# A change to a kernel

A Trainium2 kernel in Tile. Each change is traced through the code before it is run; then its result is given, and at the end why.

## The inputs

From the reference program:

~~~python
kernel_name = 'mk_adj_preln_d2_adj_512_86c548'
def setup_inputs(seed: int = 0):
    np.random.seed(seed)
    _w = jnp.asarray
    def _rec_inputs():
        import jax
        import jax.numpy as jnp
        _gk = jax.random.key(seed)
        x = -0.0003929 + 0.9999 * jax.random.normal(jax.random.fold_in(_gk, 1), (32, 512, 512), jnp.float32)
        _w = (1.0 + jnp.arange(512, dtype=jnp.float32)) ** -0.5
        _w = _w / _w.mean()
        _pij = jnp.clip(0.0078125 * _w[:, None] * _w[None, :], 0.0, 1.0)
        _a = jax.random.uniform(jax.random.fold_in(_gk, 2), (512, 512)) < _pij
        _a = jnp.logical_or(_a, jnp.eye(512, dtype=bool))
        _af = _a.astype(jnp.float32)
        _af = _af * jax.random.uniform(jax.random.fold_in(_gk, 3), (512, 512), jnp.float32, 0.05, 1)
        adj = _af
        return x, adj
    x, adj = _rec_inputs()
    def _L0_gnn_setup():
        import jax, jax.numpy as jnp
        import numpy as np
        B, N, D, O = (8, 4096, 512, 512)
        key = jax.random.key(seed)
        k1, k2, k3, k4 = jax.random.split(key, 4)
        x = jax.random.normal(k1, (B, N, D), dtype=jnp.float32)
        adj = jax.random.uniform(k2, (N, N), dtype=jnp.float32)
        weight = jax.random.normal(k3, (D, O), dtype=jnp.float32) * 0.02
        bias = jax.random.normal(k4, (O,), dtype=jnp.float32) * 0.02
        return {'x': x, 'adj': adj, 'weight': weight, 'bias': bias}
    _L0_gnn_all = _L0_gnn_setup()
    _L0_gnn_in = {k: v for k, v in _L0_gnn_all.items() if k in ('weight', 'bias', )}
    del _L0_gnn_all
    def _L1_gnn_setup():
        import jax, jax.numpy as jnp
        import numpy as np
        B, N, D, H = (4, 2048, 512, 8)
        HD = D // H
        key = jax.random.key(seed)
        ks = jax.random.split(key, 10)
        x = jax.random.normal(ks[0], (B, N, D), dtype=jnp.float32)
        adj = (jax.random.uniform(ks[1], (N, N)) < 0.1).astype(jnp.float32)
        s = 1.0 / np.sqrt(D)
        Wq = jax.random.normal(ks[2], (D, D), dtype=jnp.float32) * s
        Wk = jax.random.normal(ks[3], (D, D), dtype=jnp.float32) * s
        Wv = jax.random.normal(ks[4], (D, D), dtype=jnp.float32) * s
        Wo = jax.random.normal(ks[5], (D, D), dtype=jnp.float32) * s
        bq = jnp.zeros((D,), jnp.float32)
        bk = jnp.zeros((D,), jnp.float32)
        bv = jnp.zeros((D,), jnp.float32)
        bo = jnp.zeros((D,), jnp.float32)
        return {'x': x, 'adj': adj, 'Wq': Wq, 'bq': bq, 'Wk': Wk, 'bk': bk, 'Wv': Wv, 'bv': bv, 'Wo': Wo, 'bo': bo}
    _L1_gnn_all = _L1_gnn_setup()
    _L1_gnn_in = {k: v for k, v in _L1_gnn_all.items() if k in ('Wq', 'bq', 'Wk', 'bk', 'Wv', 'bv', 'Wo', 'bo', )}
    del _L1_gnn_all
    return {
        "x": x,
        "adj": adj,
        "L0_gnn_weight": _L0_gnn_in["weight"],
        "L0_gnn_bias": _L0_gnn_in["bias"],
        "L1_gnn_Wq": _L1_gnn_in["Wq"],
        "L1_gnn_bq": _L1_gnn_in["bq"],
        "L1_gnn_Wk": _L1_gnn_in["Wk"],
        "L1_gnn_bk": _L1_gnn_in["bk"],
        "L1_gnn_Wv": _L1_gnn_in["Wv"],
        "L1_gnn_bv": _L1_gnn_in["bv"],
        "L1_gnn_Wo": _L1_gnn_in["Wo"],
        "L1_gnn_bo": _L1_gnn_in["bo"],
    }
~~~

## The kernel

This version passes the check below. Parts that the changes do not touch are left out, as marked.

~~~python
from contextlib import ExitStack
import concourse.bass as bass
import concourse.tile as tile
from concourse import mybir
from concourse.masks import make_identity
from concourse._compat import with_exitstack
F32 = mybir.dt.float32
I32 = mybir.dt.int32
U32 = mybir.dt.uint32
AF = mybir.ActivationFunctionType
ALU = mybir.AluOpType
AX = mybir.AxisListType
PSUM = bass.MemoryType.PSUM
DRAM = bass.MemoryType.DRAM
P = 128
# ... lines 16 to 22 stand in the diff
    B, N, D = x.shape
    C = N // P
    DC = D // P
    keep = ctx.enter_context(tc.tile_pool(name="keep", bufs=1))
    def big(name):
        return keep.tile([P, C, N], F32, name=name)
    xs, hs = [big(f"x{i}") for i in range(5)], [big(f"h0_{i}") for i in range(2)]
# ... lines 30 to 36 stand in the diff
    idx = keep.tile([P, C, 8], U32, name="idx")
    flag = keep.tile([1, 1], I32, name="flag")
    ident = keep.tile([P, P], F32, name="ident")
# ... lines 40 to 62 stand in the diff
            nc.sync.dma_start(t, rows(w, 0, C))
        make_identity(nc, ident)
        nc.gpsimd.memset(ones, 1.0)
# ... lines 66 to 72 stand in the diff
            pts = [ps_l.tile([P, C, P], F32, name=f"pt{m}") for m in range(C)]
            for c in range(C):
                for m in range(C):
                    nc.tensor.transpose(pts[m][:, c, :], t[:, c, m * P:(m + 1) * P], ident)
                if c % 2 == 1:
                    yield
            for m in range(C):
                engines[m](dst[:, m, :], pts[m].rearrange("p c q -> p (c q)"))
            yield
# ... lines 82 to 98 stand in the diff
                nc.tensor.matmul(ps, wvT[:, j, i * P:(i + 1) * P], wo_s[:, j, :], start=(j == 0), stop=(j == DC - 1))
            if i == 0:
                next(flips)
                peaks(0)
                peaks(1)
            if i == 1:
                next(flips)
# ... lines 106 to 111 stand in the diff
                norms[1].power()
            nc.scalar.copy(wvo[:, i, :].rearrange("p (c q e) -> p q c e", q=4, c=4),
                           ps.rearrange("p (q c e) -> p q c e", q=4, c=4))
            if i == 1:
                next(flips)
                norms[0].relu(0)
                norms[0].relu(1)
                peaks(2)
                norms[1].offset()
                peaks(3)
            if i == 2:
                norms[1].relu(0)
                norms[1].relu(1)
        both = look.tile([P, N], F32, name="both")
        nc.vector.tensor_add(both, sel[:, 0, :], sel[:, 1, :])
        for c in range(2, C):
            nc.vector.tensor_add(both, both, sel[:, c, :])
        gap = look.tile([P, C], F32, name="gap")
        nc.vector.tensor_sub(gap, top[:, :, 0], top[:, :, 1])
        least = look.tile([P, 1], F32, name="least")
        nc.vector.tensor_reduce(least, gap, AX.X, ALU.min)
        for i in range(4):
            sum_b(nc, adjT_s, adjT, i)
# ... lines 135 to 189 stand in the diff
    b11, b12, b21, b22 = blk(t, 0, 0, half), blk(t, 0, 1, half), blk(t, 1, 0, half), blk(t, 1, 1, half)
    if i == 0:
        nc.vector.tensor_sub(s[:, 0], b12, b11)
    elif i == 1:
        nc.vector.tensor_sub(s[:, 1], b22, s[:, 0])
    elif i == 2:
        nc.vector.tensor_sub(s[:, 2], b22, b12)
    else:
        nc.vector.tensor_sub(s[:, 3], b21, s[:, 1])
class Norm:
    def __init__(self, nc, small, mhalf, src, dst, chunks):
        self.nc, self.small, self.mhalf = nc, small, mhalf
        self.src, self.dst, self.chunks = src, dst, chunks
        n = len(chunks)
        self.mv = small.tile([P, n, nc.vector.BN_AGGR_DIM], F32, name="mv")
        self.rstd = small.tile([P, n], F32, name="rstd")
        self.off = small.tile([P, n], F32, name="off")
    def stats(self, i):
        st = self.small.tile([P, self.nc.vector.BN_STATS_DIM], F32, name="st")
        self.nc.vector.bn_stats(st, self.src[:, self.chunks[i], :])
        self.nc.vector.bn_aggr(self.mv[:, i, :], st)
    def power(self):
        n = len(self.chunks)
        ve = self.small.tile([P, n], F32, name="ve")
        self.nc.vector.tensor_scalar_add(ve, self.mv[:, :, 1], EPS)
        self.nc.gpsimd.tensor_tensor(self.rstd, ve, self.mhalf[:, 0:n], ALU.pow)
    def offset(self):
        self.nc.vector.scalar_tensor_tensor(self.off, self.mv[:, :, 0], -1.0, self.rstd, op0=ALU.mult, op1=ALU.mult)
    def relu(self, i, blocks=False):
        c = self.chunks[i]
        dst, src = self.dst[:, c, :], self.src[:, c, :]
        if blocks:
            dst = dst.rearrange("p (q c e) -> p c q e", q=4, c=4)
            src = src.rearrange("p (c q e) -> p c q e", q=4, c=4)
# ... lines 224 to 236 stand in the diff
    small = ctx.enter_context(tc.tile_pool(name="small", bufs=4))
    ps_m = ctx.enter_context(tc.tile_pool(name="ps_m", bufs=6, space=PSUM))
    ps_t = ctx.enter_context(tc.tile_pool(name="ps_t", bufs=2, space=PSUM))
    dram = ctx.enter_context(tc.tile_pool(name="dram", bufs=3, space=DRAM))
    X, H0 = {0: xs[0], 1: xs[1]}, {0: hs[0], 1: hs[1]}
    PUT, H0S, H1, HS, HC, HT, HTS, Z, ZT, ZR = {}, {}, {}, {}, {}, {}, {}, {}, {}, {}
    def load_x(b):
        X[b] = xs[b % 5]
        for c in range(C):
            nc.sync.dma_start(X[b][:, c, :], x[b, c * P:(c + 1) * P, :])
    def sum_a(s, t, i):
        a11, a12, a21, a22 = blk(t, 0, 0), blk(t, 1, 0), blk(t, 0, 1), blk(t, 1, 1)
        if i == 0:
            nc.vector.tensor_add(s[:, 0], a21, a22)
        elif i == 1:
            nc.vector.tensor_sub(s[:, 1], s[:, 0], a11)
        elif i == 2:
# ... lines 254 to 267 stand in the diff
            elif piece == "p5":
                v = bank = ps_m.tile([P, 2, HALF], F32, name="mm")
                gemm(v, sa[:, 0], sb[:, 0], True)
            elif piece == "u2":
                bank = u
                gemm(u, sa[:, 1], sb[:, 1], False)
            elif piece == "c11":
                w = bank = ps_m.tile([P, 2, HALF], F32, name="mm")
                gemm(w, blk(a, 1, 0), blk(bt, 1, 0, half), True)
            elif piece == "c22":
                bank = u
                gemm(u, sa[:, 2], sb[:, 2], False)
            elif piece == "c12":
                bank = v
                gemm(v, sa[:, 3], blk(bt, 1, 1, half), False)
            else:
                bank = u
                gemm(u, blk(a, 1, 1), sb[:, 3], False)
            meanwhile = yield
            for f in meanwhile or ():
                f()
            take(piece, bank[:, :, 0:half])
    PLACE = {"p1": (0, 0), "p5": (1, 1), "u2": (0, 1), "c11": (0, 0), "c22": (1, 1), "c12": (0, 1), "c21": (1, 0)}
    def take_new(t):
        def take(piece, bank):
            dst = blk(t, *PLACE[piece])
            if piece in ("c11", "c22", "c12"):
                nc.vector.tensor_add(dst, bank, dst)
            else:
                nc.scalar.copy(dst, bank)
        return take
    def take_z(t):
        def take(piece, bank):
            i, k = PLACE[piece]
            dst = blk(t, i, k, WIDE)
            if piece in ("c11", "c22", "c12"):
                nc.vector.tensor_add(dst, bank, dst)
            else:
                for m in range(2):
                    nc.scalar.activation(dst[:, m, :], bank[:, m, :], AF.Identity,
                                         bias=cvo_c[:, 2 * i + m:2 * i + m + 1])
        return take
    def take_onto(t):
        def take(piece, bank):
            dst = blk(t, *PLACE[piece])
# ... lines 313 to 332 stand in the diff
    gap = num.tile([P, 1], F32, name="gap")
    def number_rows():
        counts = ps_t.tile([P, DC, P], F32, name="pt")
        nc.tensor.matmul(counts[:, 1, 0:C], upper, used, start=True, stop=True)
        nc.tensor.matmul(counts[:, 2, 0:1], upper, ones[:, 0:1], start=True, stop=True)
        nc.vector.tensor_add(pos, counts[:, 1, 0:C], before[:, 0:C])
        for m in range(C):
            nc.vector.tensor_scalar(other[:, m:m + 1], counts[:, 2, 0:1], float(m * P), before[:, C:C + 1],
                                    op0=ALU.add, op1=ALU.add)
        nc.vector.tensor_sub(other, other, pos)
        nc.vector.tensor_sub(pos, pos, other)
        nc.vector.tensor_mul(pos, pos, used)
        nc.vector.tensor_add(pos, pos, other)
        nc.vector.tensor_copy(dest, pos)
    def places():
        table = dram.tile([N, 1], I32, name="table", bufs=1)
        nc.sync.dma_start(table.rearrange("(c p) o -> p (c o)", p=P), dest)
        return table
    def look_up(table):
        for c in range(C):
            nc.gpsimd.indirect_dma_start(
                out=place[:, c:c + 1], out_offset=None, in_=table,
                in_offset=bass.IndirectOffsetOnAxis(ap=idx[:, c, 0:1], axis=0))
    def norm(src, dst, chunks):
        return Norm(nc, small, mhalf, src, dst, chunks)
    def ln0(b):
        H0[b] = hs[b % 2]
        return norm(X[b], H0[b], range(C))
    def add_b0(b, c):
        nc.vector.tensor_add(X[b][:, c, :], X[b][:, c, :], b0_r)
    def h0_sum(b, i):
        if i == 0:
            H0S[b] = work.tile([P, 4, 2, HALF], F32, name="h0s")
        sum_a(H0S[b], H0[b], i)
    def yT_sum(b, i):
        sum_a(yTs, yT, i)
# ... lines 369 to 376 stand in the diff
            bank = ps_m.tile([P, D], F32, name="mm")
            for d in range(DC):
                nc.tensor.matmul(bank, yT[:, d, c * P:(c + 1) * P], w0_s[:, d, :], start=(d == 0), stop=(d == DC - 1))
            for f in (yield) or ():
                f()
            nc.vector.tensor_add(X[b][:, c, :], bank, X[b][:, c, :])
    def put_h(b, c):
        if c == 0:
            HS[b] = dram.tile([N, D], F32, name="hs")
# ... lines 386 to 388 left out
        for i in range(c, c + 2):
            stored = nc.gpsimd.indirect_dma_start(
                out=HS[b], out_offset=bass.IndirectOffsetOnAxis(ap=dest[:, i:i + 1], axis=0),
                in_=H1[b][:, i, :], in_offset=None)
            nc.gpsimd.memset(gap, 0.0)
            for other_rows in PUT.setdefault(b, []):
                tc.declare_no_dep(stored.ins, other_rows.ins, reason="other rows")
            PUT[b].append(stored)
    def get_h(b):
        HC[b] = work.tile([P, S, P], F32, name="hc")
        rows = HS[b].rearrange("(s j) (q f) -> q j s f", j=32, q=4)
        for q in range(4):
            load = nc.sync.dma_start(HC[b][32 * q:32 * q + 32, :, :], rows[q][:, 0:S, :])
            for stored in PUT[b]:
                tc.add_manual_dep(load.ins, stored.ins.name, mybir.DependencyInfo(
                    mybir.DependencyClass.Sync, mybir.DependencyReason.DATA), reason="all rows")
    def get_all(b):
        for c in range(C):
            nc.gpsimd.indirect_dma_start(
                out=hs[0][:, c, :], out_offset=None, in_=HS[b],
                in_offset=bass.IndirectOffsetOnAxis(ap=idx[:, c, 0:1], axis=0))
    def transpose_all(r):
        pt = ps_t.tile([P, DC, P], F32, name="pt")
        for d in range(DC):
            nc.tensor.transpose(pt[:, d, :], hs[0][:, r, d * P:(d + 1) * P], ident)
        nc.scalar.copy(hs[1][:, :, r * P:(r + 1) * P], pt)
    def add_cvo(b, c):
        nc.vector.tensor_add(X[b][:, c, :], X[b][:, c, :], cvo)
    def layer1_rows(b):
        for r in range(C):
            bank = ps_m.tile([P, D], F32, name="mm")
            for d in range(DC):
# ... lines 421 to 431 stand in the diff
        s0, s1 = 4 * r, min(4 * r + 4, S)
        nc.vector.transpose(HT[b][:, :, 32 * s0:32 * s1].rearrange("p c (s j) -> p s c j", j=32),
                            HC[b][:, s0:s1, :].rearrange("p s (c e) -> p s c e", c=4))
    def hT_sum(b, i):
        if i == 0:
# ... lines 437 to 443 stand in the diff
            Z[b] = dram.tile([32 * S, D], F32, name="z")
            ZR[b] = work.tile([P, S, P], F32, name="hc" if b == B - 2 else "zr")
        nc.vector.transpose(ZR[b][:, s0:s1, :].rearrange("p s (c e) -> p s c e", c=4),
# ... lines 447 to 453 stand in the diff
            nc.gpsimd.indirect_dma_start(
                out=X[b][:, c, :], out_offset=None, in_=Z[b],
                in_offset=bass.IndirectOffsetOnAxis(ap=place[:, c:c + 1], axis=0), compute_op=ALU.add)
    late_z = {B - 3: sel, B - 2: yT}
    def fetch(b):
        for c in range(C):
            nc.gpsimd.indirect_dma_start(
                out=late_z[b][:, c, :], out_offset=None, in_=Z[b],
                in_offset=bass.IndirectOffsetOnAxis(ap=place[:, c:c + 1], axis=0))
    def add_z(b, c, eng):
        nc.vector.tensor_add(X[b][:, c, :], late_z[b][:, c, :], X[b][:, c, :])
        eng.dma_start(out[b, c * P:(c + 1) * P, :], X[b][:, c, :])
    def store(b):
        for c in range(C):
            nc.sync.dma_start(out[b, c * P:(c + 1) * P, :], X[b][:, c, :])
# ... lines 469 to 471 left out
                for f in todo:
                    f()
            return
        next(steps)
        for todo in work_by_step:
            try:
                steps.send(todo)
            except StopIteration:
                return
# ... lines 481 to 487 stand in the diff
                if 0 <= batch < B:
                    todo[step].append(lambda: f(batch, *args))
            put(b - 2, 15 if b == B - 1 else 1, fetch if b > B - 2 else finish)
            if b < 2:
                put(b + 2, 2 * b, load_x)
            if b > 0:
                put(b + 3, 15, load_x)
            for i, step in enumerate((0, 1, 2, 3) if b != 1 else (1, 2, 3, 4)):
                put(b + 1, step, h0_sum, i)
            put(b - 2, 14 if b == B - 1 else 0, put_z, 0, 6)
            if b == B - 1:
# ... lines 499 to 507 stand in the diff
                H1[b] = work.tile([P, C, D], F32, name="h1")
                halves = [norm(X[b], H1[b], [0, 1]), norm(X[b], H1[b], [2, 3])]
            put(b, 6 if b > 0 else 2, lambda b: halves[0].stats(0))
            put(b, 6 if b > 0 else 2, lambda b: halves[0].stats(1))
            put(b, 6 if b > 0 else 2, lambda b: halves[0].power())
            put(b, 7 if b > 0 else 3, lambda b: halves[1].stats(0))
            put(b, 7 if b > 0 else 3, lambda b: halves[0].offset())
            put(b, 8 if b > 0 else 7, lambda b: halves[0].relu(0, b < B - 1))
            put(b, 8 if b > 0 else 7, lambda b: halves[1].stats(1))
            put(b, 8 if b > 0 else 7, lambda b: halves[1].power())
            put(b, 9 if b > 0 else 7, lambda b: halves[0].relu(1, b < B - 1))
            put(b, 9, put_h, 0)
            put(b, 9 if b > 0 else 8, lambda b: halves[1].offset())
            put(b, 10 if b > 0 else 9, lambda b: halves[1].relu(0, b < B - 1))
            put(b, 10, lambda b: halves[1].relu(1, b < B - 1))
# ... lines 523 to 531 left out
            for i, step in enumerate((12, 13, 13, 14) if b in (1, B - 1) else (11, 11, 12, 12) if b < B else ()):
                put(b - 1, step, hT_sum, i)
            for i, step in enumerate((13, 13, 13, 14) if b in (0, B - 2) else (14, 15, 16, 18)):
                put(b + 1, step, yT_sum, i)
            if b < B and b != B - 2:
                put(b - 1, 20, put_z, 6, S)
            ahead = []
            put(b + 2, 8, lambda b: ahead.append(ln0(b)))
            for c, step in enumerate((9, 10, 13, 13) if b > 0 else (8, 9, 10, 11)):
                put(b + 2, step, lambda b, c: ahead[0].stats(c), c)
            put(b + 2, 14 if b > 0 else 11, lambda b: ahead[0].power())
            put(b + 2, 17 if b > 0 else 12, lambda b: ahead[0].offset())
            for c, step in enumerate((17, 18, 19, 20) if b > 0 else (12, 13, 14, 14)):
# ... lines 545 to 563 stand in the diff
        layer1_rows(B - 1)
@with_exitstack
def general_path(ctx: ExitStack, tc: tile.TileContext, x, adj, wq, bq, wk, bk, wv, bv, wo, bo, out, kept):
    nc = tc.nc
    B, N, D = x.shape
    H = D // HD
    C = N // P
    DC = D // P
    assert N == 512 and D == 512 and DC == H // 2
    xs, hs, adjT, yT, w0_s, mask, wv_s, wo_s, h1s, b0_r, ident = (
        kept[k] for k in ("xs", "hs", "adjT", "yT", "w0_s", "sel", "wv_s", "wo_s", "wvo", "b0_r", "ident"))
    consts = ctx.enter_context(tc.tile_pool(name="consts", bufs=1))
    work = ctx.enter_context(tc.tile_pool(name="work", bufs=2))
    small = ctx.enter_context(tc.tile_pool(name="small", bufs=5))
    ps_s = ctx.enter_context(tc.tile_pool(name="ps_s", bufs=4, space=PSUM))
    ps_t = ctx.enter_context(tc.tile_pool(name="ps_t", bufs=2, space=PSUM))
    ps_m = ctx.enter_context(tc.tile_pool(name="ps_m", bufs=2, space=PSUM))
    X = {}
    def load_x(b):
        X[b] = xs[b % 3]
        for c in range(C):
            nc.sync.dma_start(X[b][:, c, :], x[b, c * P:(c + 1) * P, :])
    def load_w(w, name):
        t = kept[name].rearrange("p a b n -> p a (b n)")
        nc.sync.dma_start(t, w.rearrange("(c p) o -> p c o", p=P))
        return t
    def load_row(v, name):
        t = consts.tile([P, D], F32, name=name)
        nc.gpsimd.dma_start(t, bass.AP(tensor=v.tensor, offset=v.offset, ap=[[0, P], [1, D]]))
        return t
    def load_col(v, name):
        t = consts.tile([P, DC], F32, name=name)
# ... lines 596 to 598 left out
    nc.scalar.dma_start(mask, adj.rearrange("(c p) m -> p c m", p=P))
    wq_s, bq_c = load_w(wq, "adjT_s"), load_col(bq, "bq_c")
    wk_s, bk_c = load_w(wk, "w0_t"), load_col(bk, "bk_c")
    bv_r, bo_r = load_row(bv, "bv_r"), load_row(bo, "bo_r")
    mhalf = consts.tile([P, 1], F32, name="mhalf")
    nc.gpsimd.memset(mhalf, -0.5)
    for c in range(C):
        nc.vector.tensor_scalar(mask[:, c, :], mask[:, c, :], 1.0, NEG, op0=ALU.subtract, op1=ALU.mult)
    def norm_relu(src, dst):
        st = small.tile([P, nc.vector.BN_STATS_DIM], F32, name="st")
        nc.vector.bn_stats(st, src)
        mv = small.tile([P, nc.vector.BN_AGGR_DIM], F32, name="mv")
        nc.vector.bn_aggr(mv, st)
        ve = small.tile([P, 1], F32, name="ve")
        nc.vector.tensor_scalar_add(ve, mv[:, 1:2], EPS)
        rstd = small.tile([P, 1], F32, name="rstd")
        nc.gpsimd.tensor_tensor(rstd, ve, mhalf, ALU.pow)
        nc.vector.tensor_scalar(dst, src, mv[:, 0:1], 0.0, op0=ALU.subtract, op1=ALU.max)
        nc.scalar.activation(dst, dst, AF.Copy, scale=rstd)
    H0, YT, H1, H1T, Q, K, V, OT = {}, {}, {}, {}, {}, {}, {}, {}
    def ln0(b, c):
        if c == 0:
            H0[b] = hs[0]
        norm_relu(X[b][:, c, :], H0[b][:, c, :])
        nc.gpsimd.tensor_add(X[b][:, c, :], X[b][:, c, :], b0_r)
    def aggregate(b, d):
        if d == 0:
            YT[b] = hs[1]
        ps = ps_m.tile([P, N], F32, name="mm")
        for m in range(C):
            nc.tensor.matmul(ps, H0[b][:, m, d * P:(d + 1) * P], adjT[:, m, :], start=(m == 0), stop=(m == C - 1))
        nc.scalar.copy(YT[b][:, d, :], ps)
    def layer0(b, c):
        ps = ps_m.tile([P, D], F32, name="mm")
        for d in range(DC):
            nc.tensor.matmul(ps, YT[b][:, d, c * P:(c + 1) * P], w0_s[:, d, :], start=(d == 0), stop=(d == DC - 1))
        nc.vector.tensor_add(X[b][:, c, :], ps, X[b][:, c, :])
        H1[b, c] = h1s[:, c, :]
        norm_relu(X[b][:, c, :], H1[b, c])
        nc.gpsimd.tensor_add(X[b][:, c, :], X[b][:, c, :], bo_r)
    def transpose_h(b, c):
        if c == 0:
            H1T[b] = hs[1]
        pt = ps_t.tile([P, DC, P], F32, name="pt")
        for d in range(DC):
            nc.tensor.transpose(pt[:, d, :], H1[b, c][:, d * P:(d + 1) * P], ident)
        nc.vector.tensor_copy(H1T[b][:, :, c * P:(c + 1) * P], pt)
    def query(b, o):
        if o == 0:
            Q[b] = work.tile([P, DC, N], F32, name="q")
        ps = ps_m.tile([P, N], F32, name="mm")
        for d in range(DC):
            nc.tensor.matmul(ps, wq_s[:, d, o * P:(o + 1) * P], H1T[b][:, d, :], start=(d == 0), stop=(d == DC - 1))
        nc.vector.tensor_scalar(Q[b][:, o, :], ps, bq_c[:, o:o + 1], HD ** -0.5, op0=ALU.add, op1=ALU.mult)
    def key(b, o):
        if o == 0:
            K[b] = work.tile([P, DC, N], F32, name="k")
        ps = ps_m.tile([P, N], F32, name="mm")
        for d in range(DC):
            nc.tensor.matmul(ps, wk_s[:, d, o * P:(o + 1) * P], H1T[b][:, d, :], start=(d == 0), stop=(d == DC - 1))
        nc.scalar.activation(K[b][:, o, :], ps, AF.Identity, bias=bk_c[:, o:o + 1])
    def value(b, c):
        if c == 0:
            V[b] = work.tile([P, C, D], F32, name="v")
        ps = ps_m.tile([P, D], F32, name="mm")
        for d in range(DC):
            nc.tensor.matmul(ps, H1T[b][:, d, c * P:(c + 1) * P], wv_s[:, d, :], start=(d == 0), stop=(d == DC - 1))
        nc.vector.tensor_add(V[b][:, c, :], ps, bv_r)
# ... lines 667 to 673 left out
    def scores(g):
        b, p, c0 = where(g)
        tiles = []
        for dc, s in TILES:
            c, rows = c0 + dc, slice(s * HD, (s + 1) * HD)
            ps = ps_s.tile([P, N], F32, name="s")
            nc.tensor.matmul(ps, Q[b][rows, p, c * P:(c + 1) * P], K[b][rows, p, :], start=True, stop=True)
            tiles.append(ps)
        for (dc, s), ps in zip(TILES, tiles):
            e = work.tile([P, N], F32, name="e", bufs=7)
            nc.vector.tensor_add(e, ps, mask[:, c0 + dc, :])
            nmax = small.tile([P, 1], F32, name="nmax")
            nc.vector.tensor_reduce(nmax, e, AX.X, ALU.max, negate=True)
            rs = small.tile([P, 1], F32, name="rs")
            nc.scalar.activation(e, e, AF.Exp, bias=nmax, accum_out=rs)
            ri = small.tile([P, 1], F32, name="ri")
# ... lines 690 to 692 left out
    def transpose_p(g, dc, s):
        b, p, c0 = where(g)
        c = c0 + dc
        if c == 0:
            PT[b, p, s] = work.tile([P, C, N], F32, name="pT", bufs=2)
        e = E.pop((g, dc, s))
        pt = ps_t.tile([P, C, P], F32, name="pt")
        for k in range(C):
            nc.tensor.transpose(pt[:, k, :], e[:, k * P:(k + 1) * P], ident)
        nc.scalar.copy(PT[b, p, s][:, :, c * P:(c + 1) * P], pt)
    def attend(b, p):
        if p == 0:
            OT[b] = yT
        ps = ps_m.tile([P, N], F32, name="mm")
# ... lines 707 to 712 left out
    def project(b, c):
        ps = ps_m.tile([P, D], F32, name="mm")
# ... lines 715 to 719 left out
    def at(first, piece, ahead, n=4):
# ... lines 721 to 735 left out
    for piece in (aggregate, layer0, transpose_h, query, key, value):
# ... lines 737 to 758 left out
def kernel(**inputs):
# ... lines 760 to 766 left out
    for name in _INS:
        a = _np.ascontiguousarray(inputs[name])
        arrays[f"in_{name}_dram"] = a
        args.append(nc.dram_tensor(f"in_{name}_dram", a.shape, _mybir.dt.from_np(a.dtype), kind="ExternalInput").ap())
    for i, (shape, dtype) in enumerate(_OUTS):
        dt = _mybir.dt.from_np(_np.dtype(dtype))
        args.append(nc.dram_tensor(f"out_{i}_dram", shape, dt, kind="ExternalOutput").ap())
# ... lines 774 to 778 left out
~~~

## The check

Each version is built for the chip and then run in the instruction-level simulator with its race detector on. The run must end, and the outputs must be finite and agree with the reference within bounds. A version can fail by a data race, a semaphore race, a deadlock, NaN or inf, wrong values, a read of memory that it has not written, or a refusal by the build. The simulator fills memory that was never written with NaN and refuses most reads of bytes that still belong to an earlier tile. Tile gives a tile its slot at its first write; tiles of one tag take their slots in the order in which the code first writes them, while other ready work may be reordered; a deadlock over slots is found when the kernel is built. The race detector takes semaphore waits and drains, with what follows from them, as order. Queue order serves between TensorE's matmuls and transposes, except in the row-tile case below; on another engine it does not order a compute instruction's write after an earlier compute instruction's read, whatever the distance. It also counts as data races, when nothing orders them, two engines on one PSUM bank and 32-partition quadrant, reads included; two matmuls from different row tiles of one tiling mode into one bank and quadrant; and two Pool instructions in which different Q7 cores both read or both write the same 16 partitions, the cores being counted from each operand's start partition. A wait on an engine's compute instruction covers its earlier compute instructions. Most reads of SBUF or PSUM bytes last written under another tensor's name are refused, padding included.

## Change 1, to the kernel above

~~~diff
--- before.py
+++ after.py
@@ -16,7 +16,7 @@
 HD = 64
 EPS = 1e-5
 NEG = 1e9
-S = 11
+ROOM = 336, 384
 @with_exitstack
 def gnn_two_layers(ctx: ExitStack, tc: tile.TileContext, x, adj, w0, b0, wq, bq, wk, bk, wv, bv, wo, bo, out):
     nc = tc.nc
@@ -30,7 +30,8 @@
     adjT, yT, w0_s, sel, wvo = big("adjT"), big("yT"), big("w0_s"), big("sel"), big("wvo")
     adjT_s, w0_t = (keep.tile([P, 4, 2, N // 2], F32, name=n) for n in ("adjT_s", "w0_t"))
     wv_s, wo_s = xs[3], xs[4]
-    part = keep.tile([P, D], F32, name="part")
+    cvo = keep.tile([P, D], F32, name="cvo")
+    cvo_c = keep.tile([P, DC], F32, name="cvo_c")
     b0_r = keep.tile([P, D], F32, name="b0_r")
     used = keep.tile([P, C], F32, name="used")
     before = keep.tile([P, C + 1], F32, name="before")
@@ -40,23 +41,23 @@
     ones = keep.tile([P, P], F32, name="ones")
     mhalf = keep.tile([P, C], F32, name="mhalf")
     kept = dict(xs=xs, hs=hs, adjT=adjT, yT=yT, w0_s=w0_s, sel=sel, wv_s=wv_s, wo_s=wo_s, wvo=wvo, adjT_s=adjT_s, w0_t=w0_t,
-                part=part, b0_r=b0_r, used=used, before=before, idx=idx, ident=ident, ones=ones, mhalf=mhalf)
+                cvo=cvo, cvo_c=cvo_c, b0_r=b0_r, used=used, before=before, idx=idx, ident=ident, ones=ones, mhalf=mhalf)
     with ExitStack() as tmp, tc.manual_schedule():
         look = tmp.enter_context(tc.tile_pool(name="look", bufs=1))
         small = tmp.enter_context(tc.tile_pool(name="small0", bufs=4))
         ps_l = tmp.enter_context(tc.tile_pool(name="ps_l", bufs=1, space=PSUM))
-        mask = look.tile([P, C, N], F32, name="mask")
+        adj_s, mask = (look.tile([P, C, N], F32, name=n) for n in ("adj_s", "mask"))
+        part = look.tile([P, D], F32, name="part")
         wt = [look.tile([P, DC, D], F32, name=f"wt{i}") for i in range(2)]
         bt = [look.tile([P, DC], F32, name=f"bt{i}") for i in range(2)]
         bv_c = look.tile([P, DC], F32, name="bv_c")
         wvT = yT
         def rows(w, c, n):
             return w.rearrange("(c p) o -> p c o", p=P)[:, c:c + n, :]
-        nc.sync.dma_start(wv_s[:, 0:2, :], rows(wv, 0, 2))
-        nc.scalar.dma_start(wv_s[:, 2:4, :], rows(wv, 2, 2))
-        for c in range(DC):
-            (nc.sync, nc.scalar)[c % 2].dma_start(wo_s[:, c:c + 1, :], rows(wo, c, 1))
-        for t, w in ((mask, adj), (xs[0], x[0])):
+        for t, w in ((wv_s, wv), (wo_s, wo)):
+            for c in range(DC):
+                (nc.sync, nc.scalar)[c % 2].dma_start(t[:, c:c + 1, :], rows(w, c, 1))
+        for t, w in ((adj_s, adj), (xs[0], x[0])):
             for c in (0, 2):
                 nc.sync.dma_start(t[:, c:c + 2, :], rows(w, c, 2))
         for t, w in [(wt[0], wq), (wt[1], wk), (w0_s, w0)] + [(xs[1], x[1])] * (B > 1):
@@ -66,7 +67,6 @@
         nc.gpsimd.memset(mhalf, -0.5)
         for t, v in ((bv_c, bv), (bt[0], bq), (bt[1], bk)):
             nc.gpsimd.dma_start(t, v.rearrange("(c p) -> p c", p=P))
-        nc.gpsimd.dma_start(b0_r, bass.AP(tensor=b0.tensor, offset=b0.offset, ap=[[0, P], [1, D]]))
         first = look.tile([P, 1], F32, name="first")
         nc.scalar.activation(first, ones[:, 0:1], AF.Relu)
         def transposed(t, dst, engines):
@@ -82,17 +82,19 @@
         norms = [Norm(nc, small, mhalf, xs[0], hs[0], [0, 1]), Norm(nc, small, mhalf, xs[0], hs[0], [2, 3])]
         top = look.tile([P, C, 8], F32, name="top")
         def peaks(c):
-            nc.vector.tensor_scalar(mask[:, c, :], mask[:, c, :], 1.0, NEG, op0=ALU.subtract, op1=ALU.mult)
             nc.vector.max(top[:, c, :], mask[:, c, :])
             nc.vector.tensor_scalar(sel[:, c, :], mask[:, c, :], top[:, c, 0:1], None, op0=ALU.is_equal)
-        for _ in transposed(wv_s, wvT, (nc.scalar.copy, nc.scalar.copy, nc.vector.tensor_copy, nc.vector.tensor_copy)):
+        for _ in transposed(wv_s, wvT, (nc.scalar.copy, nc.vector.tensor_copy, nc.scalar.copy, nc.vector.tensor_copy)):
             pass
+        for c in range(C):
+            nc.scalar.activation(mask[:, c, :], adj_s[:, c, :], AF.Copy, bias=-1.0)
+            nc.scalar.activation(mask[:, c, :], mask[:, c, :], AF.Copy, scale=NEG)
         for j in range(DC):
             if j == 0:
                 nc.vector.tensor_scalar_mul(part, wo_s[:, 0, :], bv_c[:, 0:1])
             else:
                 nc.vector.scalar_tensor_tensor(part, wo_s[:, j, :], bv_c[:, j:j + 1], part, op0=ALU.mult, op1=ALU.add)
-        flips = transposed(mask, adjT, (nc.scalar.copy,) * 4)
+        flips = transposed(adj_s, adjT, (nc.scalar.copy,) * 4)
         for i in range(DC):
             ps = ps_l.tile([P, D], F32, name="mm", bufs=2)
             for j in range(DC):
@@ -106,6 +108,8 @@
                 for n in (0, 1):
                     norms[0].stats(n)
                 norms[0].power()
+                for v, r in ((b0, b0_r), (bo, cvo)):
+                    nc.gpsimd.dma_start(r, bass.AP(tensor=v.tensor, offset=v.offset, ap=[[0, P], [1, D]]))
                 norms[1].stats(0)
                 norms[0].offset()
                 norms[1].stats(1)
@@ -135,55 +139,76 @@
         sums = look.tile([P, 4], F32, name="sums")
         few = ps_l.tile([P, 4, C], F32, name="few")
         many = ps_l.tile([P, 4, C], F32, name="many")
+        count, need, sure = (look.tile([P, 1], F32, name=n) for n in ("count", "need", "sure"))
+        def squares(i):
+            nc.scalar.activation(bt[i], bt[i], AF.Square, accum_out=sums[:, 2 * i + 1:2 * i + 2])
+            nc.scalar.activation(wt[i], wt[i], AF.Square, accum_out=sums[:, 2 * i:2 * i + 1])
+        def decide():
+            nc.vector.tensor_reduce(count, many[:, 0, :], AX.X, ALU.add)
+            fits = look.tile([P, 1], F32, name="fits")
+            nc.vector.tensor_scalar(fits, count, float(ROOM[0]), None, op0=ALU.is_le)
+            nc.vector.tensor_scalar(count, count, float(ROOM[1]), fits, op0=ALU.is_le, op1=ALU.add)
+            nc.vector.tensor_reduce(need, many[:, 1, :], AX.X, ALU.add)
+            nc.vector.tensor_scalar(need, need, 130.0, 1000.0, op0=ALU.mult, op1=ALU.add)
+            nc.vector.tensor_tensor(sure, least, need, ALU.is_gt)
+            nc.vector.tensor_mul(sure, sure, count)
         for d in range(DC):
             ps = ps_l.tile([P, N], F32, name="mm", bufs=2)
             for m in range(C):
-                if d == 3 and m == 1:
+                if d == 2 and m == 0:
                     nc.tensor.matmul(many[:, 0, :], ones, used, start=True, stop=True)
                     nc.tensor.matmul(many[:, 1, :], ones, sums, start=True, stop=True)
+                if d == 3 and m == 0:
+                    nc.tensor.matmul(few[0:1, 1, 0:1], sure, ones[:, 0:1], start=True, stop=True)
+                if d == 3 and m == 2:
+                    bias = ps_l.tile([P, D], F32, name="pt0")
+                    nc.tensor.matmul(bias, ones, part, start=True, stop=True)
                 nc.tensor.matmul(ps, hs[0][:, m, d * P:(d + 1) * P], adjT[:, m, :], start=(m == 0), stop=(m == C - 1))
-            if d < 2:
-                nc.scalar.activation(bt[d], bt[d], AF.Square, accum_out=sums[:, 2 * d + 1:2 * d + 2])
+            if d == 0:
+                squares(0)
             nc.scalar.copy(yT[:, d, :], ps)
-            if d < 2:
-                nc.scalar.activation(wt[d], wt[d], AF.Square, accum_out=sums[:, 2 * d:2 * d + 1])
-            if d == 1:
+            if d == 0:
+                squares(1)
                 for m in range(C):
                     nc.tensor.matmul(few[:, 0, m:m + 1], both[:, m * P:(m + 1) * P], ones[:, 0:1], start=True, stop=True)
+                if B > 1:
+                    norms.append(Norm(nc, small, mhalf, xs[1], hs[1], range(C)))
+                    norms[2].stats(0)
                 nc.vector.tensor_scalar_min(used, few[:, 0, :], 1.0)
                 if B > 1:
-                    norms.append(Norm(nc, small, mhalf, xs[1], hs[1], range(C)))
-                    for c in range(C):
+                    for c in range(1, C):
                         norms[2].stats(c)
                     norms[2].power()
-                for i in range(4):
+                for i in range(2):
                     sum_b(nc, w0_t, w0_s, i)
                 if B > 1:
                     norms[2].offset()
-            if d == 2 and B > 1:
-                for c in range(C):
-                    norms[2].relu(c)
-        count = look.tile([P, 1], F32, name="count")
-        nc.vector.tensor_reduce(count, many[:, 0, :], AX.X, ALU.add)
-        nc.vector.tensor_scalar(count, count, float(32 * S), None, op0=ALU.is_le)
-        need = look.tile([P, 1], F32, name="need")
-        nc.vector.tensor_reduce(need, many[:, 1, :], AX.X, ALU.add)
-        nc.vector.tensor_scalar(need, need, 130.0, 1000.0, op0=ALU.mult, op1=ALU.add)
-        sure = look.tile([P, 1], F32, name="sure")
-        nc.vector.tensor_tensor(sure, least, need, ALU.is_gt)
-        nc.vector.tensor_mul(sure, sure, count)
-        nc.tensor.matmul(few[0:1, 1, 0:1], sure, ones[:, 0:1], start=True, stop=True)
+            if d == 1:
+                decide()
+                nc.vector.memset(before[:, 0:1], 0.0)
+                for m in range(1, C + 1):
+                    nc.vector.tensor_add(before[:, m:m + 1], before[:, m - 1:m], many[:, 0, m - 1:m])
         nc.vector.tensor_copy(flag, few[0:1, 1, 0:1])
-        nc.vector.memset(before[:, 0:1], 0.0)
-        for m in range(1, C + 1):
-            nc.vector.tensor_add(before[:, m:m + 1], before[:, m - 1:m], many[:, 0, m - 1:m])
         for c in range(C):
             nc.vector.max_index(idx[:, c, :], top[:, c, :], mask[:, c, :])
+        nc.vector.tensor_add(cvo, bias, cvo)
+        nc.vector.tensor_mul(part.rearrange("p (c q e) -> p c q e", q=4, c=4),
+                             cvo.rearrange("p (q c e) -> p c q e", q=4, c=4),
+                             ident.rearrange("p (q e) -> p q e", q=4).unsqueeze(1).broadcast_to([P, 4, 4, 32]))
+        nc.vector.tensor_reduce(cvo_c, part.rearrange("p (c n) -> p c n", c=DC), AX.X, ALU.add)
+        if B > 1:
+            for c in range(C):
+                norms[2].relu(c)
+        for c in range(C):
+            nc.vector.tensor_add(xs[0][:, c, :], xs[0][:, c, :], b0_r)
     single = nc.values_load(flag[0:1, 0:1])
-    with tc.If(single > P - 1) as cmp:
-        single_path(tc, x, wv, bv, wo, bo, out, kept)
+    with tc.If(single > 2 * P - 1) as cmp:
+        single_path(tc, x, wv, bv, wo, bo, out, kept, ROOM[0])
     with cmp.Else():
-        general_path(tc, x, adj, wq, bq, wk, bk, wv, bv, wo, bo, out, kept)
+        with tc.If(single > P - 1) as cmp2:
+            single_path(tc, x, wv, bv, wo, bo, out, kept, ROOM[1])
+        with cmp2.Else():
+            general_path(tc, x, adj, wq, bq, wk, bk, wv, bv, wo, bo, out, kept)
 def blk(t, chunks, cols, half=256):
     return t[:, 2 * chunks:2 * chunks + 2, cols * half:(cols + 1) * half]
 def sum_b(nc, s, t, i, half=256):
@@ -224,13 +249,14 @@
         self.nc.scalar.activation(dst, src, AF.Relu,
                                   bias=self.off[:, i:i + 1], scale=self.rstd[:, i:i + 1])
 @with_exitstack
-def single_path(ctx: ExitStack, tc: tile.TileContext, x, wv, bv, wo, bo, out, kept):
+def single_path(ctx: ExitStack, tc: tile.TileContext, x, wv, bv, wo, bo, out, kept, room):
     nc = tc.nc
     B, N, D = x.shape
     C, DC = N // P, D // P
-    HALF, WIDE = N // 2, 16 * S
-    xs, hs, adjT, yT, w0_s, sel, wvo, adjT_s, w0_t, part, b0_r, used, before, idx, ident, ones, mhalf = (
-        kept[k] for k in ("xs", "hs", "adjT", "yT", "w0_s", "sel", "wvo", "adjT_s", "w0_t", "part", "b0_r", "used",
+    HALF, WIDE = N // 2, room // 2
+    S = (room + 31) // 32
+    xs, hs, adjT, yT, w0_s, sel, wvo, adjT_s, w0_t, cvo, cvo_c, b0_r, used, before, idx, ident, ones, mhalf = (
+        kept[k] for k in ("xs", "hs", "adjT", "yT", "w0_s", "sel", "wvo", "adjT_s", "w0_t", "cvo", "cvo_c", "b0_r", "used",
                           "before", "idx", "ident", "ones", "mhalf"))
     consts = ctx.enter_context(tc.tile_pool(name="consts", bufs=1))
     work = ctx.enter_context(tc.tile_pool(name="work", bufs=1))
@@ -254,14 +280,14 @@
             nc.vector.tensor_sub(s[:, 2], a11, a21)
         else:
             nc.vector.tensor_sub(s[:, 3], a12, s[:, 1])
-    def product(a, sa, bt, sb, take, half=HALF, pieces=("p1", "p5", "u2", "c11", "c22", "c12", "c21")):
+    def product(a, sa, bt, sb, take, half=HALF):
         def gemm(bank, lhs, rhs, first):
             for m in range(2):
                 for k in range(2):
                     nc.tensor.matmul(bank[:, m, 0:half], lhs[:, k, m * P:(m + 1) * P], rhs[:, k, :],
                                      start=(first and m == 0 and k == 0), stop=(k == 1), skip_group_check=True)
         u, v, w = None, None, None
-        for piece in pieces:
+        for piece in ("p1", "p5", "u2", "c11", "c22", "c12", "c21"):
             if piece == "p1":
                 u = bank = ps_m.tile([P, 2, HALF], F32, name="mm")
                 gemm(u, blk(a, 0, 0), blk(bt, 0, 0, half), True)
@@ -313,20 +339,10 @@
             nc.vector.tensor_add(dst, bank, dst)
         return take
     wvo_t = consts.tile([P, 4, 2, HALF], F32, name="wvo_t")
-    cvo = consts.tile([P, D], F32, name="cvo")
-    cvo_c = consts.tile([P, DC], F32, name="cvo_c")
     dest = consts.tile([P, C], I32, name="dest")
     place = consts.tile([P, C], I32, name="place")
     pos = consts.tile([P, C], F32, name="pos")
     yTs = sel.rearrange("p c (a n) -> p c a n", a=2)
-    def add_up():
-        ps = ps_m.tile([P, D], F32, name="mm")
-        nc.tensor.matmul(ps, ones, part, start=True, stop=True)
-        nc.vector.tensor_add(cvo, ps, cvo)
-        nc.vector.tensor_mul(part.rearrange("p (c q e) -> p c q e", q=4, c=4),
-                             cvo.rearrange("p (q c e) -> p c q e", q=4, c=4),
-                             ident.rearrange("p (q e) -> p q e", q=4).unsqueeze(1).broadcast_to([P, 4, 4, 32]))
-        nc.vector.tensor_reduce(cvo_c, part.rearrange("p (c n) -> p c n", c=DC), AX.X, ALU.add)
     num = ctx.enter_context(tc.tile_pool(name="num", bufs=1))
     upper = num.tile([P, P], F32, name="upper")
     other = num.tile([P, C], F32, name="other")
@@ -369,8 +385,6 @@
     def aggregate(b):
         return product(H0[b], H0S[b], adjT, adjT_s, take_new(yT))
     def layer0(b):
-        if b in (1, B - 1):
-            return product(yT, yTs, w0_s, w0_t, take_onto(X[b]), pieces=("p1", "p5", "u2", "c22", "c11", "c12", "c21"))
         return product(yT, yTs, w0_s, w0_t, take_onto(X[b]))
     def layer0_rows(b):
         for c in range(C):
@@ -421,11 +435,11 @@
                 if d == 2 and r + 1 < C:
                     transpose_all(r + 1)
                 nc.tensor.matmul(bank, hs[1][:, d, r * P:(r + 1) * P], wvo[:, d, :], start=(d == 0), stop=(d == DC - 1))
-            for bz, c in ((), ((B - 3, 0), (B - 3, 1)), ((B - 3, 2), (B - 3, 3)), [(B - 2, c) for c in range(C)])[r]:
-                add_z(bz, c, nc.sync if bz == B - 3 else nc.scalar)
             x_r = X[b][:, r, :].rearrange("p (q c e) -> p q c e", q=4, c=4)
             nc.vector.tensor_add(x_r, bank.rearrange("p (c q e) -> p q c e", q=4, c=4), x_r)
             nc.sync.dma_start(out[b, r * P:(r + 1) * P, :], X[b][:, r, :])
+            for i in range(2):
+                add_z(B - 3 + r // 2, 2 * (r % 2) + i, nc.sync if r < 2 else nc.scalar)
     def transpose_h(b, r):
         if r == 0:
             HT[b] = adjT[:, :, 0:32 * S] if b == B - 2 else work.tile([P, DC, 32 * S], F32, name="hT")
@@ -437,7 +451,9 @@
             HTS[b] = adjT_s[:, :, :, 0:WIDE] if b == B - 2 else work.tile([P, 4, 2, WIDE], F32, name="hTs")
         sum_b(nc, HTS[b], HT[b], i, WIDE)
     def layer1(b):
-        ZT[b] = work.tile([P, DC, 32 * S], F32, name="zs")
+        ZT[b] = work.tile([P, DC, 32 * S], F32, name="h0s" if b == B - 2 else "zs")
+        if room < 32 * S:
+            nc.gpsimd.memset(ZT[b][:, :, room:32 * S], 0.0)
         return product(wvo, wvo_t, HT[b], HTS[b], take_z(ZT[b]), WIDE)
     def put_z(b, s0, s1):
         if b not in Z:
@@ -447,7 +463,7 @@
                             ZT[b][:, :, 32 * s0:32 * s1].rearrange("p c (s j) -> p s c j", j=32))
         rows = Z[b].rearrange("(s j) (q f) -> q j s f", j=32, q=4)
         for q in range(4):
-            eng = nc.scalar if b == B - 2 and s0 == 0 and q > 1 else nc.sync
+            eng = nc.scalar if q > 1 and (b, s0) in ((B - 3, 6), (B - 2, 0)) else nc.sync
             eng.dma_start(rows[q][:, s0:s1, :], ZR[b][32 * q:32 * q + 32, s0:s1, :])
     def finish(b):
         for c in range(C):
@@ -481,7 +497,6 @@
     with tc.manual_schedule():
         nc.gpsimd.affine_select(out=upper, in_=ones, compare_op=ALU.is_ge, fill=0.0, base=-1,
                                 pattern=[[1, P]], channel_multiplier=-1)
-        nc.gpsimd.dma_start(cvo, bass.AP(tensor=bo.tensor, offset=bo.offset, ap=[[0, P], [1, D]]))
         for b in range(B + 1):
             todo = [[] for _ in range(21)]
             def put(batch, step, f, *args):
@@ -499,9 +514,6 @@
                 put(b - 2, 13, put_z, 6, S)
             for r, step in enumerate((10, 11, 12) if b in (1, B - 1) else (5, 7, 8) if b < B else ()):
                 put(b - 1, step, transpose_h, r)
-            if b == 0:
-                for step, c in ((0, 0), (0, 1), (1, 2), (2, 3)):
-                    put(0, step, add_b0, c)
             for c, step in enumerate((1, 3, 9, 12) if b == 0 else (9, 10, 11, 12) if b == B - 2 else (14, 15, 17, 19)):
                 put(b + 1, step, add_b0, c)
             if b < B:
@@ -545,19 +557,21 @@
                 put(b + 2, step, lambda b, c: ahead[0].relu(c), c)
             if b == 0:
                 put(0, 1, lambda b: number_rows())
+                for i in (2, 3):
+                    put(0, 12, lambda b, i: sum_b(nc, w0_t, w0_s, i), i)
                 todo[3] += todo[4] + todo[5] + todo[6]
                 run(layer0_rows(0), todo[0:4])
+            if b == B - 1:
+                put(b, 18, lambda b: transpose_all(0))
             if b == 1:
                 tables = []
                 put(1, 0, lambda b: tables.append(places()))
                 put(1, 11, lambda b: look_up(tables[0]))
                 for i, step in enumerate((5, 5, 6, 6)):
                     put(1, step, lambda b, i: sum_a(wvo_t, wvo, i), i)
-                put(1, 11, lambda b: add_up())
             if 0 < b < B:
                 run(layer0(b), todo[0:7])
             elif b == B:
-                transpose_all(0)
                 run(None, todo[0:7])
             run(aggregate(b + 1) if b + 1 < B else layer1(b - 2) if b < B else None, todo[7:14])
             run(layer1(b - 1) if 0 < b < B and b != B - 2 else None, todo[14:21])
~~~

### Trace

1. The hunks in order.
 - Constants: `S = 11` becomes `ROOM = 336, 384`.
 - Kept tiles: `part` leaves `keep`; `cvo` [128,512] and `cvo_c` [128,4] enter it.
 - Look tiles: `adj_s` is added beside `mask`, and `part` moves here. The `wv` loads are re-split, and the `b0` load leaves its old place.
 - `peaks` loses its mask arithmetic; ScalarE builds `mask` from `adj_s`, and `flips` reads `adj_s`.
 - `b0_r` and `cvo` are loaded by gpsimd DMA at a point inside the `wvo` loop.
 - The aggregate loop gains `squares`, `decide`, the matmul into `few[0:1, 1, 0:1]`, and `bias` under tag `pt0`. The matmuls into `many` move to d=2, m=0.
 - After the loop: `cvo`, `cvo_c`, `norms[2].relu`, and `b0_r` added to `xs[0]`.
 - The branch becomes three-way.
 - `single_path` takes `room`; `add_up` and the `pieces` argument go.
 - `layer1_rows`, `layer1`, `put_z` and the step lists are rearranged.

2. Mask arithmetic. `nc.scalar.activation(mask[:, c, :], adj_s[:, c, :], AF.Copy, bias=-1.0)` and then `scale=NEG` give (adj-1)·1e9, which is the old formula. All four chunks of `mask` are traced before the first `peaks(0)`, and `adj_s` is filled by the two DMAs at c=0 and c=2. `flips` now transposes the same raw adjacency that was loaded before. This part is sound.

3. Space. `keep` holds 14 tiles of 8 KiB (five xs, two hs, adjT, yT, w0_s, sel, wvo, adjT_s, w0_t), 112 KiB, and about 6 KiB of smaller ones. `look` holds adj_s, mask and two wt, 32 KiB, with part, both and small tiles near 5 KiB. About 155 KiB is far from the limit. PSUM in `ps_l`: pt0 to pt3 take 4 banks, mm takes 2, few and many take 2, total 8. `bias` takes tag `pt0` of equal size (4·128 fp32 = 512 fp32), so no ninth bank appears.

4. `squares`. At d=0, `squares(0)` writes `sums` columns 1 and 0, and `squares(1)` writes columns 3 and 2. All four columns exist before the matmul that takes `sums` at d=2. `used` is written at d=0 from `few[:, 0, :]`, after the four column matmuls. The inputs of the `many` matmuls are therefore complete.

5. Does `decide` read `many` after something has written it? The loop is run by hand.
 - d=0: the m loop issues four matmuls into `ps`; no condition on d=2 or d=3 is met. Then squares, `few` and `used`.
 - d=1: again four matmuls into `ps` and `nc.scalar.copy(yT[:, d, :], ps)`. Then `if d == 1:` calls `decide()`.
 - Inside it: `nc.vector.tensor_reduce(count, many[:, 0, :], AX.X, ALU.add)` and `nc.vector.tensor_reduce(need, many[:, 1, :], AX.X, ALU.add)`.
 - Next, `nc.vector.tensor_add(before[:, m:m + 1], before[:, m - 1:m], many[:, 0, m - 1:m])` reads `many` for m=1 to 4.
 - d=2, m=0: only here come `nc.tensor.matmul(many[:, 0, :], ones, used, ...)` and the one into `many[:, 1, :]`.
 The reads stand one whole trip before the writes.

6. Could another line write `many` earlier? `many = ps_l.tile([P, 4, C], F32, name="many")` is a fresh tile with its own tag in a bufs=1 pool. The printed mentions of it are these two matmuls, the two reductions and the `before` adds. The lines of this section are all visible, so no earlier producer is hidden.

7. Could scheduling put the matmul ahead of the reduction? The section is under `tc.manual_schedule()`, and dependencies are tracked in traced order. The later matmul is a write after the read, so the edge makes it wait for the reduction rather than the reverse. The reads therefore meet bytes that no instruction of this kernel has written, on every schedule. The Trainium skill's PSUM page says nothing resets PSUM data within a process and a kernel starts with what the previous one left; the simulator holds NaN there and the check refuses such a read.

8. Consequences if execution went on: `count`, `need` and `sure` would be derived from NaN, `flag` would follow, and `before`, which `number_rows` consumes, would be NaN too. The read itself comes earlier than any of these. How the builder treats a tile read before its first write, which is also when it gets its slot, is not shown by the code; the defect remains a read without a producer.

9. The other new reads. `sure` is used at d=3, m=0, after its traced write. `bias` matmuls `ones` with `part`, finished before the `wvo` loop. `cvo` has its gpsimd DMA before `tensor_add(cvo, bias, cvo)`. For `cvo_c`, `part` is rewritten by the masked product first.

10. `single_path` shapes. room=336 gives S=11 and WIDE=168; 32·S=352, so columns 336 to 351 of `ZT` need the new memset, which covers them. room=384 gives S=12 and WIDE=192, with nothing left over. Tag `h0s` for `ZT` at B-2 holds 4·384·4 = 6144 bytes inside its 8 KiB slot. The moved `transpose_all(0)` depends on where `get_all` is queued, and that line is left out.

11. Weighing. The certain fault is at d=1: `decide()` and the `before` sums consume `many`, whose matmuls are traced at d=2, m=0. It lies in the shared preamble, ahead of either `single_path`, and holds on every schedule. The forecast is a refused read of never-written memory; NaN downstream or a build refusal are the lesser possibilities.

Verdict before the run: it reads memory that it has not written, or goes out of bounds (chance of passing: 3 in 100).

### Result

The version read memory that it had not written, or went out of bounds.

~~~text
RuntimeError: Attempt to read data for psum tensor many_267 (id: 14) accessed memory that's uninitialized
~~~

## Trying a fix

Step 5 of the trace found this fault. The uninitialized psum tensor `many_267` in the message is the tile `many`: `decide()` and the `before` sums read it at d=1, while its two matmuls are first issued at d=2, m=0. Moving those readers to the tail of d=2 supplies the producer.

~~~diff
--- before.py
+++ after.py
@@ -184,5 +184,5 @@
                 if B > 1:
                     norms[2].offset()
-            if d == 1:
+            if d == 2:
                 decide()
                 nc.vector.memset(before[:, 0:1], 0.0)
~~~

Both `many` matmuls now precede their readers, and `sure` is still written before its matmul at d=3, m=0. `used` and all four columns of `sums` come from d=0. No tile is added, so PSUM stays at eight banks, and the waits between VectorE and TensorE form no cycle. What remains is a second fault behind this first read, in the three-way branch or the rearranged steps of `single_path`; that is the smaller likelihood. Chance of passing: 86 in 100.

The patched version passed the check.

The pass confirms that `decide()` and the `before` sums now have their producer; the patched version was not run on a chip. It is a cure and adds no other order. Issuing both `many` matmuls at d=1, m=0 would also do by the code, since `used` and `sums` are complete after d=0.

## Why change 1 failed

The deciding rule, that memory never written may as a rule not be read, comes from the check. The kernel before the change kept it by issuing both matmuls at d=3, m=1 and reading `many` only after the loop.

A chip would be harmed (not run). The Trainium skill's PSUM page says that data persist across executes. `flag`, which picks the path, and `before`, which numbers the rows, would come from leftover PSUM values.

The trace in hindsight. The forecast before the run was right. Step 5 decided it, and step 6 closed the question of a hidden writer.

One phrase in step 5 is false: the reads stand "one whole trip before the writes". They end trip d=1 and the writes open trip d=2 at m=0, so no full trip lies between. The conclusion does not depend on it.

Step 8's doubt about the builder is settled: the build went through and the simulator refused the read. Step 10 left `transpose_all(0)` open because of a left-out line. The patched version keeps its new place and passes, so the check found no fault there on the path that its inputs took; the line itself stays unprinted.

To carry over. When a change moves the readers or the writers of a tile within an unrolled loop, check that its first write is traced before its first read: compare their trips, and within one trip their places.
